# A change to a kernel

A Trainium2 kernel in raw Bass. Each change is traced through the code before it is run; then its result is given, and at the end why.

## The inputs

From the reference program:

~~~python
kernel_name = 'mk_seq_postln_d2_jaxref_r4_341c7e'
~~~

The reference program's inputs, by name, type and shape:

~~~text
L0_attn_x: float32 [4, 512, 512]
L0_attn_qk_w: float32 [512, 512]
L0_attn_vg_w: float32 [1024, 512]
L0_attn_o_w: float32 [512, 512]
L0_attn_a_w: float32 [16, 512]
L0_attn_b_w: float32 [16, 512]
L0_attn_b_bias: float32 [16]
L0_attn_beta_bias: float32 [16]
L0_attn_A_log: float32 [16]
L0_attn_dt_bias: float32 [16]
L0_attn_q_conv_w: float32 [256, 1, 4]
L0_attn_k_conv_w: float32 [256, 1, 4]
L0_attn_v_conv_w: float32 [512, 1, 4]
L0_ffn_gate_weight: float32 [8, 512]
L0_ffn_gate_up_weights: float32 [8, 704, 512]
L0_ffn_down_weights: float32 [8, 512, 352]
L0_ffn_shared_gate_up: float32 [1408, 512]
L0_ffn_shared_down: float32 [512, 704]
L1_attn_in_proj_w: float32 [2048, 512]
L1_attn_conv_w: float32 [1024, 4]
L1_attn_conv_b: float32 [1024]
L1_attn_x_proj_w: float32 [160, 1024]
L1_attn_dt_proj_w: float32 [1024, 128]
L1_attn_dt_proj_b: float32 [1024]
L1_attn_A_log: float32 [1024, 16]
L1_attn_D: float32 [1024]
L1_attn_out_proj_w: float32 [512, 1024]
L1_ffn_W_up: float32 [2048, 512]
L1_ffn_W_gate: float32 [2048, 512]
L1_ffn_W_down: float32 [512, 2048]
~~~

## The kernel

This version passes the check below. Parts that the changes do not touch are left out, as marked.

~~~python
from contextlib import ExitStack
import numpy as np
import concourse.bass as bass
from concourse import mybir
F32 = mybir.dt.float32
F32R = mybir.dt.float32r
U32 = mybir.dt.uint32
ALU = mybir.AluOpType
ACT = mybir.ActivationFunctionType
AX_X = mybir.AxisListType.X
ds = bass.ds
P = 128
B, T, D = 4, 512, 512
KT = D // P
NTOK = B * T
H, DK, DV = 16, 16, 32
CH = 16
NCH = T // CH
HG = 2
TL = HG * B
SCALE = DK ** -0.5
NQKV = 8
# ... lines 23 to 37 left out
    def link(self, ins):
        self.n += 1
        ins.then_inc(self.sem, 1)
        self.eng.wait_ge(self.sem, self.base + self.n)
STAGE = 4
def build(nc, a, out):
    ctx = ExitStack()
    with ctx:
# ... lines 46 to 75 left out
        ar = sb("arena", [P, 47104])
        def view(at, size, pat=None, **kw):
            v = ar[:, at:at + size]
            return v.rearrange(pat, **kw) if pat else v
# ... lines 80 to 92 left out
        EX = 36864
        acc = view(EX, 1024, "p (s t) -> p s t", s=2)
        qks = view(EX + 1024, 2048, "p (c t) -> p c t", c=4)
        sq = view(EX + 3072, 2048, "p (c t) -> p c t", c=4)
        gst = view(EX + 5120, 2048, "p (c t) -> p c t", c=4)
        vst = view(EX + 7168, 2048, "p (c t) -> p c t", c=4)
        rows = view(EX + 9216, 1024, "p (s t) -> p s t", s=2)
# ... lines 100 to 107 left out
        tmpA = sb("tmpA", [P, 4, 512])
        dec = sb("dec", [P, 4, TL * NCH])
        bcol, nbg, gC, dcol = (dec[:, i].rearrange("p (l c) -> p l c", l=TL) for i in range(4))
        tA = tmpA[:].rearrange("p a t -> p (a t)")
        S = tA[:, 0:512].rearrange("p (s l v) -> p s l v", s=2, l=TL)
        R = tA[:, 512:1024].rearrange("p (s l v) -> p s l v", s=2, l=TL)
        Vn = tA[:, 1024:1536].rearrange("p (s l v) -> p s l v", s=2, l=TL)
        kst = tA[:, 1536:2048].rearrange("p (g w m) -> p g w m", g=HG, w=2)
# ... lines 116 to 122 left out
        selk = const(2 * 32).rearrange("p (c h) -> p c h", c=2)
        selkT = const(2 * P).rearrange("p (c m) -> p c m", c=2)
# ... lines 125 to 130 left out
        convw = const(NQKV * 4).rearrange("p (c j) -> p c j", c=NQKV)
        hp = const(4)
        wab = const(KT * 32).rearrange("p (k m) -> p k m", k=KT)
# ... lines 134 to 137 left out
        epsc = sb("epsc", [P, 4])
# ... lines 139 to 143 left out
        negA = sb("negA", [H, 1])
        bb = sb("bb", [H, 1])
        psum = ctx.enter_context(nc.psum_tensor("psum", [P, 8, 512], F32))
        g_scr = scratch("g_scr", (B, P, 4 * T))
        v_tok = scratch("v_tok", (B, T, H * DV))
        o_fm = scratch("o_fm", (B, H * DV, T))
        m_scr = scratch("m_scr", (P, TL * T))
        t_scr = scratch("t_scr", (P, TL * T))
        names = """consts xload wload conv_mm first_ok conv_ok qs_ok g_mm g_free g_out vt_out ab_mm gt_mm gt_a gt_d
        gt_row sq_ok nrm_mm std_ok rinv_ok bc_mm bc_used ab_used dch ach pch ini kx_ok g1_mm g_ev m_out
        m_in t_out t_in v_in pt_ok kx2_ok qx_ok tx_ok ax_ok kt_mm kdx_ok ks_mm r_ok tr_mm vn_ok st_mm
        s_ok o_mm o_ok osq_ok ostd_ok og_ok ms_mm kst_ok kst_mm xl_in on2 orv y_mm x_ok ln_mean ln_c
# ... lines 156 to 161 left out
        names += [f"o_out{b}" for b in range(B)] + ["ol_in0", "ol_in1"]
        s = {n: sem(n) for n in names}
        lnsq = tmpA[:]
        lnstd = dec[:, 0:2].rearrange("p a t -> p (a t)")
# ... lines 166 to 172 stand in the diff
        gu = view(25856, 4 * GUW, "p (s w) -> p s w", s=4)
        dn = view(30464, 4 * D, "p (s w) -> p s w", s=4)
        hs = view(32512, 1024, "p (s t) -> p s t", s=2)
        hu = view(33536, 1024, "p (s t) -> p s t", s=2)
# ... lines 177 to 201 left out
        spe = tmpA[:].rearrange("p c t -> p (c t)")
# ... lines 203 to 206 left out
        tu = view(11264, 1024, "p (s t) -> p s t", s=2)
        ta = view(12288, 1024, "p (s t) -> p s t", s=2)
        bc_scr = scratch("bc_scr", (B, 2 * NS, T))
        def attn_post_sync(sp):
# ... lines 211 to 225 stand in the diff
        def ln_act(act, q):
            square_act(act, q)
            root_act(act, q)
        def square_act(act, q):
            act.wait_ge(s["ln_c"], q + 1)
            nc.scalar.activation(lnsq, x[:, :, (q % B) * T:(q % B + 1) * T], ACT.Square).then_inc(s["ln_sq"], 1)
        def root_act(act, q):
            act.wait_ge(s["ln_var"], q + 1)
            nc.scalar.activation(lnstd, psum[:, 7], ACT.Sqrt, bias=epsc[:, 1:2]).then_inc(s["ln_std"], 1)
# ... lines 235 to 237 left out
        def center_dve(dve, q):
            v = nc.vector
            xb = x[:, :, (q % B) * T:(q % B + 1) * T]
            dve.wait_ge(s["ln_mean"], q + 1)
            v.tensor_tensor(xb, xb, psum[:, 7].unsqueeze(1).broadcast_to([P, KT, T]), ALU.subtract).then_inc(s["ln_c"], 1)
        def scale_dve(dve, q):
            v = nc.vector
            xb = x[:, :, (q % B) * T:(q % B + 1) * T]
            dve.wait_ge(s["ln_std"], q + 1)
            v.reciprocal(lnrs, lnstd).then_inc(s["ln_c2"], 1)
            dve.wait_ge(s["ln_c2"], q + 1)
            v.tensor_tensor(xb, xb, lnrs.unsqueeze(1).broadcast_to([P, KT, T]), ALU.mult).then_inc(s["ln_done"], 1)
# ... lines 250 to 252 left out
        def mean_pe(pe, q):
            mm = nc.tensor.matmul
            pe.wait_ge(s["x_ok"], q + 1)
            xb = x[:, :, (q % B) * T:(q % B + 1) * T]
            for k in range(KT):
                ins = mm(psum[:, 7], onesd[:], xb[:, k], start=(k == 0), stop=(k == KT - 1))
            ins.then_inc(s["ln_mean"], 1)
        def var_pe(pe, q):
            mm = nc.tensor.matmul
            pe.wait_ge(s["ln_sq"], q + 1)
            for k in range(KT):
                ins = mm(psum[:, 7], onesd[:], lnsq[:, k], start=(k == 0), stop=(k == KT - 1))
# ... lines 265 to 286 left out
        def scan_sync(sp):
            sp.wait_ge(s["y_mm"], 2 * B)
# ... lines 289 to 336 left out
        def moe_pool(pool):
# ... lines 338 to 341 left out
            with pool.Fori(0, B * NC0 // 2) as h:
                for u in range(2):
# ... lines 344 to 346 left out
                    nc.gpsimd.tensor_tensor(hm[:, u], hs[:, u], hu[:, u], ALU.mult).then_inc(s["f_m1"], 1)
# ... lines 348 to 350 left out
                    nc.gpsimd.tensor_tensor(ha[:, u], hm[:, u], hc[:, u], ALU.mult).then_inc(s["f_act"], 1)
        def scan_pool(pool):
            for b in range(B):
                for it in range(ITS):
# ... lines 355 to 358 left out
                    for q in range(4):
                        k, j = 4 * f + q, 4 * h + 2 * (q % 2)
                        pool.wait_ge(s["red_mm"], k + 1)
                        nc.gpsimd.tensor_tensor(dB[:, q], du[:, j:j + 2],
                                                BC[:, f % 2, 0, q // 2].unsqueeze(1).broadcast_to([P, 2, T]),
                                                ALU.mult).then_inc(s["db_ok"], 1)
        def ternary_pool(pool):
            pool.sem_inc(s["t_act"], 2)
            with pool.Fori(0, B * NC1 // 2) as h:
                for u in range(2):
# ... lines 369 to 372 left out
                    nc.gpsimd.tensor_tensor(ta[:, u], ts[:, u], tu[:, u], ALU.mult).then_inc(s["t_act"], 1)
        def route_exp(act, b):
            act.wait_ge(s["rt_d"], 2 * b + 1)
            nc.scalar.activation(r_e, r_e, ACT.Exp).then_inc(s["rt_a"], 1)
# ... lines 377 to 381 left out
        def moe_act(act):
# ... lines 383 to 397 left out
            def round_x(b):
                if b >= 2:
                    act.wait_ge(s["y_mm"], B + b - 1)
# ... lines 401 to 414 left out
        def scan_act(act):
# ... lines 416 to 420 left out
            def first_tap(b, c):
# ... lines 422 to 426 left out
                nc.scalar.activation(cacc[:, c % 2], psum[:, 4 + c % 2], ACT.Identity, scale=mamc[:, c, 3:4],
                                     bias=mamc[:, c, 4:5]).then_inc(s["c_first"], 1)
# ... lines 429 to 441 left out
            def dt_in(b, c0):
                for c in (c0, c0 + 1):
                    act.wait_ge(s["dt_mm"], NDT * b + c + 1)
                    if b >= 2 and c == 0:
                        act.wait_ge(s["y_mm"], 2 * B + b - 1)
                    nc.scalar.activation(dt[:, b % 2, c], psum[:, 4 + c % 2], ACT.Identity, bias=dtb2[:, c:c + 1]).then_inc(s["dt_ok"], 1)
            def exp_half(b, h):
# ... lines 449 to 452 left out
                nc.scalar.activation(spe, spe, ACT.Exp, scale=-1.0).then_inc(s["sp_a"], 1)
            def log_half(b, h):
                act.wait_ge(s["sp_d"], 2 * b + h + 1)
                nc.scalar.activation(spu, spu, ACT.Ln).then_inc(s["sp_a"], 1)
# ... lines 457 to 528 left out
        def ternary_act(act):
# ... lines 530 to 532 left out
            for w in range(3):
                for h in range(4):
                    m = tgu[h][:, :, w] if w < 2 else tdn[h // 2][:, 4 * (h % 2):4 * (h % 2) + 4]
                    nc.scalar.activation(tg, m, ACT.Abs, accum_out=tsc[:, 4 * w + h:4 * w + h + 1]).then_inc(s["ab_ok"], 1)
# ... lines 537 to 539 left out
            def evac(n, u):
                act.wait_ge(s["t_act"], n + 1)
                act.wait_ge(s["t_g"], n + 1)
                nc.scalar.activation(ts[:, u % 2], psum[:, 4], ACT.Silu, scale=tsc[:, 15:16]).then_inc(s["t_s"], 1)
                act.wait_ge(s["t_u"], n + 1)
                nc.scalar.activation(tu[:, u % 2], psum[:, 5], ACT.Identity, scale=tsc[:, 16:17]).then_inc(s["t_up"], 1)
# ... lines 546 to 548 left out
            for b in range(B):
                act.wait_ge(s["y_mm"], 3 * B)
# ... lines 551 to 564 left out
        def route_dve(dve, b, ch):
# ... lines 566 to 571 left out
            v.tensor_tensor(r_e, r_lg, r_top[:, :, 0:1].broadcast_to([P, 4, E]), ALU.subtract).then_inc(s["rt_d"], 1)
# ... lines 573 to 581 left out
            v.tensor_tensor(r_m1, r_m0, r_inv.unsqueeze(2).broadcast_to([P, 4, E]), ALU.mult).then_inc(s["rt_d"], 1)
        def route_rest(dve, b):
# ... lines 584 to 587 left out
            v.tensor_tensor(cbl[0:E, b], psum[0:E, 6], cbh[0:E, b].bitcast(F32), ALU.subtract).then_inc(s["cl_ok"], 1)
        def residual_only(dve, q):
            xb = x[:, :, (q % B) * T:(q % B + 1) * T]
            dve.wait_ge(s["y_mm"], q + 1)
            nc.vector.tensor_tensor(xb, xb, psum[:, 0:4], ALU.add).then_inc(s["x_ok"], 1)
        def moe_dve(dve):
            v = nc.vector
            def split_gu(n, u):
# ... lines 596 to 599 left out
                v.tensor_tensor(gul[:, u % 2], gu[:, u, 0:2 * D], guh[:, u % 2, 0:2 * D].bitcast(F32),
                                ALU.subtract).then_inc(s["f_gs"], 1)
            def split_dn(n, u):
# ... lines 603 to 606 left out
                v.tensor_tensor(dnl[:, u % 2], dn[:, u], dnh[:, u % 2].bitcast(F32), ALU.subtract).then_inc(s["f_ds"], 1)
            def rest(n, u):
                dve.wait_ge(s["f_hh"], n + 1)
                v.tensor_tensor(hal[:, u % 2], ha[:, u % 2], hah[:, u % 2].bitcast(F32), ALU.subtract).then_inc(s["f_hl"], 1)
            def rest_x(b):
                dve.wait_ge(s["xh_ok"], b + 1)
                v.tensor_tensor(xl[:, b % 2], x[:, :, b * T:(b + 1) * T], xh[:, b % 2].bitcast(F32), ALU.subtract).then_inc(s["xl_ok"], 1)
# ... lines 614 to 641 left out
        def residual_dve(dve, q):
            xb = x[:, :, (q % B) * T:(q % B + 1) * T]
            dve.wait_ge(s["y_mm"], q + 1)
            nc.vector.tensor_tensor(xb, xb, psum[:, 0:4], ALU.add).then_inc(s["x_ok"], 1)
            dve.wait_ge(s["x_ok"], q + 1)
            ln_dve(dve, q)
        def scan_dve(dve):
# ... lines 649 to 661 left out
            def log1p_parts(b, h):
                dve.wait_ge(s["sp_a"], 4 * b + 2 * h + 1)
                ch.link(v.tensor_scalar(spu, spe, 1.0, None, ALU.add))
                v.scalar_tensor_tensor(out=spe, in0=spu, scalar=-1.0, in1=spe, op0=ALU.add, op1=ALU.subtract).then_inc(s["sp_d"], 1)
            def softplus(b, h):
# ... lines 667 to 670 left out
                v.scalar_tensor_tensor(out=d, in0=d, scalar=0.0, in1=spu, op0=ALU.max, op1=ALU.add).then_inc(s["sp_f"], 1)
            def times_dt(b, h):
                dve.wait_ge(s["sp_f"], 2 * b + h + 1)
                dve.wait_ge(s["c_sil"], NDT * b + 4 * h + 4)
                v.tensor_tensor(du[:, 4 * h:4 * h + 4], dt[:, b % 2, 4 * h:4 * h + 4], xs[:, b % 2, 4 * h:4 * h + 4],
                                ALU.mult).then_inc(s["du_ok"], 1)
            def scan(b, it, q):
# ... lines 678 to 680 left out
                for i in range(2):
                    v.tensor_tensor_scan(dB[:, q, i], dA[:, q % 2, i], dB[:, q, i], 0.0, ALU.mult, ALU.add).then_inc(s["sc"], 1)
                if k:
                    times_c(k - 1)
            def times_c(k):
# ... lines 686 to 689 left out
                v.tensor_tensor(dB[:, q], dB[:, q], BC[:, f % 2, 1, q // 2].unsqueeze(1).broadcast_to([P, 2, T]),
                                ALU.mult).then_inc(s["hc_ok"], 1)
            def gate(b, c):
                xc, yc = xs[:, b % 2, c], dt[:, b % 2, c]
                dve.wait_ge(s["ys_ok"], NDT * b + c + 1)
                v.scalar_tensor_tensor(out=yc, in0=xc, scalar=mamd[:, c:c + 1], in1=yc, op0=ALU.mult,
                                       op1=ALU.add).then_inc(s["y_ok"], 1)
                dve.wait_ge(s["y_ok"], NDT * b + c + 1)
                dve.wait_ge(s["z_mm"], NDT * b + c + 1)
                v.tensor_tensor(yc, yc, psum[:, 4 + c % 2], ALU.mult).then_inc(s["z_ok"], 1)
            def residual_tile(b, m):
                xb = x[:, m, b * T:(b + 1) * T]
                if m < 3:
                    dve.wait_ge(s["out_mm"], 3 * b + m + 1)
                else:
                    dve.wait_ge(s["y_mm"], 2 * B + b + 1)
                v.tensor_tensor(xb, xb, psum[:, OUT_BANK[m]], ALU.add).then_inc(s["res_ok" if m < 3 else "x_ok"], 1)
# ... lines 707 to 751 left out
        def ternary_dve(dve):
# ... lines 753 to 772 left out
            for h in range(4):
                for w in range(3):
                    quantise(w, h)
                if h == 0:
                    dve.wait_ge(s["xh_ok"], B + 1)
                    v.tensor_tensor(txl, x[:, :, 0:T], txh.bitcast(F32), ALU.subtract).then_inc(s["xl_ok"], 1)
                if h == 1:
                    scale_dve(dve, 3 * B - 1)
            def rest(n, u):
                dve.wait_ge(s["th_ok"], n + 1)
                v.tensor_tensor(tal[u], ta[:, u % 2], tah[u].bitcast(F32), ALU.subtract).then_inc(s["tl_ok"], 1)
            def residual(b):
                q = 3 * B + b
                xb = x[:, :, b * T:(b + 1) * T]
                dve.wait_ge(s["y_mm"], q + 1)
                v.scalar_tensor_tensor(out=xb, in0=psum[:, 0:4], scalar=tsc[:, 17:18], in1=xb, op0=ALU.mult,
                                       op1=ALU.add).then_inc(s["x_ok"], 1)
            for b in range(B):
                if b:
                    dve.wait_ge(s["xh_ok"], B + b + 1)
                    v.tensor_tensor(txl, x[:, :, b * T:(b + 1) * T], txh.bitcast(F32), ALU.subtract).then_inc(s["xl_ok"], 1)
# ... lines 794 to 820 left out
        def moe_pe(pe):
            mm = nc.tensor.matmul
            R = lambda v: v
            for b in range(B):
                def gate_up(n, u):
# ... lines 826 to 840 left out
                    mm(psum[:, 6], sel, cbl[0:E + 1, b], start=False, stop=True).then_inc(s["f_c"], 1)
# ... lines 842 to 871 left out
                pe.drain().then_inc(s["y_mm"], 1)
            ln_pe(pe, 2 * B - 1)
        def scan_pe(pe):
            mm = nc.tensor.matmul
# ... lines 876 to 915 left out
            def dt_tiles(b, c0):
# ... lines 917 to 920 left out
                for c in (c0, c0 + 1):
                    pe.wait_ge(s["dt_ok"], NDT * b + c + 1)
                    mm(psum[:, 4 + c % 2], dtw[:, c * P:(c + 1) * P], xdt, start=True, stop=True).then_inc(s["dt_mm"], 1)
# ... lines 924 to 938 left out
            def output(b, m, h):
# ... lines 940 to 954 left out
                if h:
                    ins.then_inc(s["cw_used"], 1)
                    pe.drain().then_inc(s["out_mm" if m < 3 else "y_mm"], 1)
# ... lines 958 to 998 left out
        def ternary_pe(pe):
            mm = nc.tensor.matmul
            pe.wait_ge(s["x_ok"], 3 * B)
            pe.wait_ge(s["ab_ok"], 12)
            mm(psum[:, 7, 0:12], onesd[:], tsc[:, 0:12], start=True, stop=True).then_inc(s["sum_mm"], 1)
# ... lines 1004 to 1006 left out
            for b in range(B):
# ... lines 1008 to 1017 left out
                for c in range(NC1):
# ... lines 1019 to 1021 left out
                    for w, done, free in ((0, "t_g", "t_s"), (1, "t_u", "t_up")):
                        pe.wait_ge(s[free], n + 1)
                        for k in range(KT):
                            wt = qgu[c // 4][:, c % 4, w, k * P:(k + 1) * P]
                            mm(psum[:, 4 + w], wt, txh[:, k], start=(k == 0), stop=False)
                            ins = mm(psum[:, 4 + w], wt, txl[:, k], start=False, stop=(k == KT - 1))
# ... lines 1028 to 1038 left out
                pe.drain().then_inc(s["y_mm"], 1)
            ln_pe(pe, 4 * B - 1)
        @block.sync
        def _(sp):
# ... lines 1043 to 1047 left out
            for b in range(B):
                sp.wait_ge(s["g_free"], 2 + 8 * b + 4)
                sp.dma_start(g_scr[b], gst.rearrange("p c t -> p (c t)")).then_inc(s["g_out"], 16)
                sp.wait_ge(s["g_free"], 2 + 8 * b + 8)
                sp.dma_start(v_tok[b].rearrange("(t p) c -> p t c", p=P), vtok).then_inc(s["vt_out"], 16)
# ... lines 1053 to 1060 left out
            sp.wait_ge(s["vt_out"], 16 * B)
            sp.wait_ge(s["pt_ok"], 1)
            for hg in range(HG):
                for h in range(8):
                    c = (hg * 8 + h) * DV
                    sp.dma_start(V16[16 * h:16 * h + 16, hg],
# ... lines 1067 to 1084 left out
        def _(pool):
            ch = Chain(pool, s["pch"])
            nc.gpsimd.memset(epsc[:, 0:1], EPS_L2).then_inc(s["ini"], 1)
            nc.gpsimd.memset(epsc[:, 1:2], EPS_LN).then_inc(s["ini"], 1)
            nc.gpsimd.memset(epsc[:, 2:3], EPS_RMS).then_inc(s["ini"], 1)
            nc.gpsimd.memset(onesd[:], 1.0 / D).then_inc(s["ini"], 1)
            pool.wait_ge(s["consts"], 16)
            pool.wait_ge(s["bc_used"], 4 + 4 * B)
            def expand(dst, src, i, done):
                nc.gpsimd.tensor_tensor(dst.rearrange("p l (h j) -> p l h j", h=8),
                                        src[:, :, ds(i * CH, CH)].unsqueeze(2).broadcast_to([P, TL, 8, CH]),
                                        bmask.unsqueeze(1).unsqueeze(3).broadcast_to([P, TL, 8, CH]),
                                        ALU.mult).then_inc(done, 1)
            with pool.Fori(0, NCH // 2) as half:
                for u in range(2):
# ... lines 1100 to 1109 left out
            for b in range(B):
                u = b % 2
                pool.wait_ge(s[f"ol_in{u}"], 32 * (b // 2 + 1))
                nc.gpsimd.tensor_tensor(gl[:, u], gl[:, u], ot[:, u], ALU.mult).then_inc(s["og_ok"], 1)
# ... lines 1114 to 1120 left out
        def _(act):
            ch = Chain(act, s["ach"])
            act.wait_ge(s["ini"], 4)
            act.sem_inc(s["o_ok"], 2)
            act.wait_ge(s["consts"], 16)
            act.sem_inc(s["g_free"], 2)
            ch.link(nc.scalar.activation(small[0:H, 0:1], hp[0:H, 3:4], ACT.Exp))
# ... lines 1128 to 1133 stand in the diff
                        act.wait_ge(s["conv_mm"], NQKV * b + c + 1)
                        if c >= 2 or b:
# ... lines 1136 to 1149 stand in the diff
                if b:
                    act.wait_ge(s["vt_out"], 16 * b)
                for i in range(4):
# ... lines 1153 to 1176 stand in the diff
                    act.wait_ge(s["ks_mm"], c + u + 1)
                    act.wait_ge(s["o_ok"], c + u + 2)
                    nc.scalar.copy(kst, psum[:, 2 * u:2 * u + 2, 0:2 * P].rearrange("p g (w m) -> p g w m", w=2)).then_inc(s["kst_ok"], 1)
                    act.wait_ge(s["tr_mm"], c + u + 1)
                    nc.scalar.copy(Vn[:, u], psum[:, 6, 256:512].rearrange("p (l v) -> p l v", l=TL)).then_inc(s["vn_ok"], 1)
            def o_square(b):
# ... lines 1183 to 1185 left out
                nc.scalar.activation(osq, ot[:, b % 2], ACT.Square).then_inc(s["osq_ok"], 1)
            def o_root(b):
                if b:
                    act.wait_ge(s["on2"], 4 * b)
                for j in range(4):
                    act.wait_ge(s["ms_mm"], 4 * b + j + 1)
                    nc.scalar.activation(ostd[:, j], psum[:, 4 + j % 2], ACT.Sqrt, bias=epsc[:, 2:3]).then_inc(s["ostd_ok"], 1)
            o_square(0)
            o_root(0)
# ... lines 1195 to 1205 stand in the diff
            route_exp(act, B - 1)
            route_out(act, B - 1)
            if STAGE >= 2:
                moe_act(act)
            if STAGE >= 3:
                scan_act(act)
            if STAGE >= 4:
                ternary_act(act)
        @block.vector
# ... lines 1215 to 1220 stand in the diff
            dve.sem_inc(s["f_ds"], 4)
            dve.sem_inc(s["f_hl"], 2)
            dve.sem_inc(s["tl_ok"], 2)
            dve.sem_inc(s["bc_used"], 4)
            dve.sem_inc(s["ab_used"], 2)
            dve.sem_inc(s["g_ev"], 2)
            dve.sem_inc(s["kdx_ok"], 1)
            for b in range(B):
                for c in range(NQKV):
                    dve.wait_ge(s["first_ok"], NQKV * b + c + 1)
                    o = acc[:, c % 2]
                    ps = psum[:, 6 + c % 2]
                    for j in (1, 2, 3):
                        ins = v.scalar_tensor_tensor(out=o[:, j:], in0=ps[:, 0:T - j], scalar=convw[:, c, 3 - j:4 - j],
                                                     in1=o[:, j:], op0=ALU.mult, op1=ALU.add)
# ... lines 1236 to 1255 stand in the diff
                    v.scalar_tensor_tensor(out=dst, in0=qks[:, i], scalar=SCALE if i < 2 else 1.0,
                                           in1=psum[:, (i + 1) % 2], op0=ALU.mult, op1=ALU.mult).then_inc(s["bc_used"], 1)
                dve.wait_ge(s["bc_used"], 4 + 4 * (b + 1))
                for hg in range(HG):
                    l = hg * B + b
                    dve.wait_ge(s["ab_mm"], 2 * b + hg + 1)
                    pa, pb = psum[:, 2], psum[:, 3]
                    a0, a1, gm, t3 = (tmpA[:, i] for i in range(4))
                    ch.link(v.tensor_tensor(a0, pa, smask, ALU.mult))
                    ch.link(v.tensor_tensor(a1, pa, a0, ALU.subtract))
                    ch.link(v.tensor_tensor_scan(LT[:, l], a0, delta, 0.0, ALU.mult, ALU.add))
                    ch.link(v.tensor_tensor_scan(gm, a0, a1, 0.0, ALU.mult, ALU.add))
                    ch.link(v.tensor_tensor(QT[:, l], KQ[:, 1, l], gm, ALU.mult))
                    ch.link(v.tensor_tensor(t3, gm, delta, ALU.mult))
                    c3 = "p (c i) -> p c i"
                    ch.link(v.tensor_reduce(nbg[:, l], t3.rearrange(c3, i=CH), AX_X, ALU.add))
                    ch.link(v.tensor_tensor(t3, pb, delta, ALU.mult))
                    ch.link(v.tensor_reduce(bcol[:, l], t3.rearrange(c3, i=CH), AX_X, ALU.add))
                    ch.link(v.scalar_tensor_tensor(out=nbg[:, l], in0=nbg[:, l], scalar=-1.0, in1=bcol[:, l],
                                                   op0=ALU.mult, op1=ALU.mult))
                    ch.link(v.tensor_tensor(LTB[:, l], LT[:, l], delta, ALU.subtract))
                    ch.link(v.tensor_copy(gC[:, l], gm.rearrange(c3, i=CH)[:, :, CH - 1]))
                    ch.link(v.tensor_copy(dcol[:, l], LT[:, l].rearrange(c3, i=CH)[:, :, CH - 1]))
                    v.tensor_tensor(LTB[:, l], LTB[:, l], pb, ALU.mult).then_inc(s["ab_used"], 1)
            dve.wait_ge(s["ab_used"], 2 + 2 * B)
            with dve.Fori(0, NCH // 2) as half:
                for u in range(2):
# ... lines 1283 to 1285 left out
                    v.tensor_tensor(MT[:, :, ds((c + u) * CH, CH)], g[:, :, 0:CH], LTB[:, :, ds((c + u) * CH, CH)], ALU.mult)
                    v.tensor_tensor(AT[:, :, ds((c + u) * CH, CH)], g[:, :, CH:2 * CH], LT[:, :, ds((c + u) * CH, CH)],
                                    ALU.mult).then_inc(s["g_ev"], 1)
            dve.wait_ge(s["g_out"], 16 * B)
            dve.wait_ge(s["vt_out"], 16 * B)
            ch.link(v.tensor_copy(PT, dl16.unsqueeze(2).broadcast_to([P, CH, 2 * TL, CH])))
            dve.wait_ge(s["m_in"], 128)
            for i in range(1, CH):
                t = ptmp[:, 0:2 * TL * i * i].rearrange("p (l j m) -> p l j m", l=2 * TL, j=i)
                ch.link(v.tensor_tensor(t, PT[:, 0:i, :, 0:i].rearrange("p j l m -> p l j m"),
                                        PM[:, 0:i, :, i].rearrange("p m l -> p l m").unsqueeze(2).broadcast_to([P, 2 * TL, i, i]),
                                        ALU.mult))
                ch.link(v.tensor_reduce(PT[:, 0:i, :, i].rearrange("p j l -> p l j"), t, AX_X, ALU.add, negate=True))
            dve.sem_inc(s["pt_ok"], 1)
            dve.wait_ge(s["v_in"], 256)
            ch.link(v.tensor_tensor(V, V, bcol.unsqueeze(3).broadcast_to([P, TL, NCH, DV]), ALU.mult))
            dve.wait_ge(s["t_in"], 16)
            def expand(dst, src, i, done):
                v.tensor_tensor(dst.rearrange("p l (h j) -> p l h j", h=8),
                                src[:, :, ds(i * CH, CH)].unsqueeze(2).broadcast_to([P, TL, 8, CH]),
                                bmask.unsqueeze(1).unsqueeze(3).broadcast_to([P, TL, 8, CH]), ALU.mult).then_inc(done, 1)
            v.memset(S[:, 0], 0.0).then_inc(s["s_ok"], 1)
            with dve.Fori(0, NCH // 2) as half:
                for u in range(2):
# ... lines 1310 to 1316 left out
                    v.tensor_tensor(R[:, u], p1, nbg[:, :, ds(i, 1)].broadcast_to([P, TL, DV]), ALU.mult).then_inc(s["dvx"], 1)
                    dve.wait_ge(s["dvx"], 2 * i + 1)
                    v.tensor_tensor(R[:, u], R[:, u], V[:, :, ds(i, 1), :].rearrange("p l o v -> p l (o v)"), ALU.add).then_inc(s["r_ok"], 1)
                    dve.wait_ge(s["kt_mm"], 2 + i + 1)
                    v.tensor_tensor(KDX[:, u], psum[:, 4:6].rearrange("p s (l m) -> p (s l) m", m=P),
                                    dcol[:, :, ds(i, 1)].broadcast_to([P, TL, P]), ALU.mult).then_inc(s["kdx_ok"], 1)
                    dve.wait_ge(s["s_ok"], i + 1)
                    v.tensor_tensor(S[:, 1 - u], S[:, u], gC[:, :, ds(i, 1)].broadcast_to([P, TL, DV]), ALU.mult).then_inc(s["dvx"], 1)
                    dve.wait_ge(s["dvx"], 2 * i + 2)
                    dve.wait_ge(s["st_mm"], i + 1)
                    v.tensor_tensor(S[:, 1 - u], S[:, 1 - u], psum[:, 7, 0:256].rearrange("p (l v) -> p l v", l=TL),
                                    ALU.add).then_inc(s["s_ok"], 1)
                    dve.wait_ge(s["o_mm"], 2 + i + 1)
                    v.tensor_tensor(O[:, :, :, ds(i * CH, CH)], kst[:, :, 1].rearrange("p g (h i) -> p g h i", h=8),
# ... lines 1331 to 1352 stand in the diff
            route_dve(dve, B - 1, ch)
            route_rest(dve, B - 1)
            if STAGE >= 2:
                moe_dve(dve)
# ... lines 1357 to 1361 left out
        def _(pe):
            mm = nc.tensor.matmul
# ... lines 1364 to 1374 left out
            for b in range(B):
                pe.wait_ge(s["xload"], 64)
                xb = xin[:, :, b * T:(b + 1) * T]
                def proj(c, bank, done):
# ... lines 1379 to 1419 stand in the diff
                    pe.wait_ge(s["kx_ok"], c + u + 1)
                    pe.wait_ge(s["g_ev"], c + u + 1)
                    for l in range(TL):
                        ins = mm(psum[:, u, l * 32:(l + 1) * 32], KX[:, u, l], KQ[:, :, l, ds((c + u) * CH, CH)], start=True, stop=True)
                    ins.then_inc(s["g1_mm"], 1)
            with pe.Fori(0, NCH // 2) as half:
                for u in range(2):
# ... lines 1427 to 1432 left out
                    for l in range(TL):
                        q = DV * (l % B)
                        ins = mm(psum[q:q + DV, 2 * u + l // B, 0:2 * P], S[:, u, l], KQX[:, u, l].rearrange("p w m -> p (w m)"),
# ... lines 1436 to 1445 left out
                    for g in range(HG):
# ... lines 1447 to 1451 left out
                    for l in range(TL):
                        ins = mm(psum[:, 6, 256 + l * DV:256 + (l + 1) * DV], TX[:, u, l], R[:, u, l], start=True, stop=True)
# ... lines 1454 to 1456 left out
                    for l in range(TL):
                        ins = mm(psum[:, 7, l * DV:(l + 1) * DV], KDX[:, u, l], Vn[:, u, l], start=True, stop=True)
                    ins.then_inc(s["st_mm"], 1)
                    pe.wait_ge(s["ax_ok"], i + 1)
                    for l in range(TL):
                        q = DV * (l % B)
                        ins = mm(psum[q:q + DV, 6, l // B * P:(l // B + 1) * P], Vn[:, u, l], AX_[:, u, l], start=True, stop=True)
                    ins.then_inc(s["o_mm"], 1)
            def mean_squares(b):
                pe.wait_ge(s["osq_ok"], b + 1)
                if b == 0:
                    pe.wait_ge(s["kdx_ok"], 1 + NCH)
                for j in range(4):
                    if 4 * b + j >= 2:
                        pe.wait_ge(s["ostd_ok"], 4 * b + j - 1)
# ... lines 1472 to 1490 stand in the diff
            logits_pe(pe, B - 1)
            weights_pe(pe, B - 1)
            if STAGE >= 2:
# ... lines 1494 to 1498 left out
def kernel(**inp):
# ... lines 1500 to 1512 left out
    selk = np.zeros((P, 2, 32), f)
    selkT = np.zeros((P, 2, P), f)
    for c in range(2):
        for h in range(8):
            selk[16 * h:16 * h + 16, c, 8 * c + h] = 1
            for r in (0, 32):
                selkT[r + 8 * c + h, c, 16 * h:16 * h + 16] = 1
# ... lines 1520 to 1526 left out
    convw = conv.reshape(NQKV, P, 4).transpose(1, 0, 2)
    hp = np.zeros((P, 4), f)
    for i, n in enumerate(("L0_attn_dt_bias", "L0_attn_b_bias", "L0_attn_beta_bias", "L0_attn_A_log")):
        hp[:H, i] = g[n]
# ... lines 1531 to 1534 left out
    cst = np.concatenate([flat(np.ascontiguousarray(v)) for v in (
        np.eye(P, dtype=f), selk, selkT, bones, delta, smask, bmask, dl16, iota8, convw, hp,
        lhs(np.concatenate([g["L0_attn_a_w"], g["L0_attn_b_w"]])), lhs(g["L0_ffn_gate_weight"]), mamc, mamd, malog)], axis=1)
    arrays = {
# ... lines 1539 to 1541 left out
        "wo": lhs(g["L0_attn_o_w"]),
# ... lines 1543 to 1586 left out
~~~

## The check

Each version is built for the chip and then run in the instruction-level simulator with its race detector on. The run must end, and the outputs must be finite and agree with the reference within bounds. A version can fail by a data race, a semaphore race, a deadlock, NaN or inf, wrong values, a read of memory that it has not written, or a refusal by the build. The simulator fills memory that was never written with NaN and refuses most reads of bytes that still belong to an earlier tile.

## Change 1, to the kernel above

~~~diff
--- before.py
+++ after.py
@@ -166,7 +166,6 @@
         lnrs = dec[:, 2:4].rearrange("p a t -> p (a t)")
         ot = view(37888, 4096, "p (s k t) -> p s k t", s=2, k=KT)
         gl = view(41984, 4096, "p (s k t) -> p s k t", s=2, k=KT)
-        on = view(32512, 2048, "p (k t) -> p k t", k=KT)
         osq = view(34560, 2048, "p (k t) -> p k t", k=KT)
         ostd = view(20480, 2048, "p (k t) -> p k t", k=KT)
         wo = view(23808, 2048, "p (k m) -> p k m", k=KT)
@@ -211,15 +210,16 @@
             for b in range(B):
                 sp.dma_start(o_fm[b].rearrange("(g v) t -> v g t", v=DV),
                              O[DV * b:DV * b + DV].rearrange("p g h t -> p (g h) t")).then_inc(s[f"o_out{b}"], 16)
-            sp.dma_start(x, a["x"]).then_inc(s["xl_in"], 16)
-            sp.dma_start(wo, a["wo"]).then_inc(s["xl_in"], 16)
             for b in range(B):
                 u = b % 2
                 if b >= 2:
-                    sp.wait_ge(s["on2"], 4 * (b - 1))
+                    sp.wait_ge(s["y_mm"], b - 1)
                 sp.wait_ge(s[f"o_out{b}"], 16)
                 sp.dma_start(ot[:, u], o_fm[b].rearrange("(k p) t -> p k t", p=P)).then_inc(s[f"ol_in{u}"], 16)
                 sp.dma_start(gl[:, u].rearrange("p k t -> p (k t)"), g_scr[b]).then_inc(s[f"ol_in{u}"], 16)
+                if b == 0:
+                    sp.dma_start(wo, a["wo"]).then_inc(s["xl_in"], 16)
+                    sp.dma_start(x, a["x"]).then_inc(s["xl_in"], 16)
             if STAGE == 1:
                 sp.wait_ge(s["ln_done"], B)
                 sp.dma_start(out, x).then_inc(s["out_done"], 16)
@@ -1128,6 +1128,7 @@
             ch.link(nc.scalar.mul(negA[:], small[0:H, 0:1], -1.0))
             ch.link(nc.scalar.activation(bb[:], hp[0:H, 1:2], ACT.Identity, bias=hp[0:H, 2:3]))
             rw = rows[0:H]
+            gt = [gst[0:H, i] for i in range(4)]
             for b in range(B):
                 for c in range(NQKV + 1):
                     if c < NQKV:
@@ -1136,14 +1137,35 @@
                             act.wait_ge(s["qs_ok"], NQKV * b + c - 1)
                         nc.scalar.activation(acc[:, c % 2], psum[:, 6 + c % 2], ACT.Identity,
                                              scale=convw[:, c, 3:4]).then_inc(s["first_ok"], 1)
+                    if c == 2:
+                        act.wait_ge(s["gt_mm"], b + 1)
+                        if b:
+                            act.wait_ge(s["g_out"], 16 * b)
+                            act.wait_ge(s["ab_mm"], 2 * b)
+                        ch.link(nc.scalar.activation(rw[:, 1], psum[0:H, 3], ACT.Sigmoid, bias=bb[:]))
+                        ch.link(nc.scalar.activation(gt[0], psum[0:H, 2], ACT.Identity, bias=hp[0:H, 0:1]))
+                        ch.link(nc.scalar.activation(gt[1], gt[0], ACT.Abs))
+                        nc.scalar.activation(gt[1], gt[1], ACT.Exp, scale=-1.0).then_inc(s["gt_a"], 1)
+                    if c == 3:
+                        act.wait_ge(s["gt_d"], 2 * b + 1)
+                        nc.scalar.activation(gt[3], gt[2], ACT.Ln).then_inc(s["gt_a"], 1)
                     if c:
                         if c == 1 and b:
                             act.wait_ge(s["bc_used"], 4 + 4 * b)
                         act.wait_ge(s["conv_ok"], 2 + NQKV * b + c)
                         dst = qks[:, c - 1] if c <= 4 else vst[:, c - 5]
                         nc.scalar.activation(dst, acc[:, (c - 1) % 2], ACT.Silu).then_inc(s["qs_ok"], 1)
-                if b:
-                    act.wait_ge(s["g_out"], 16 * b)
+                    if c == 4:
+                        act.wait_ge(s["qs_ok"], NQKV * b + 4)
+                        nc.scalar.activation(sq, qks, ACT.Square).then_inc(s["sq_ok"], 1)
+                    if c == 5:
+                        act.wait_ge(s["gt_d"], 2 * b + 2)
+                        nc.scalar.activation(rw[:, 0], gt[0], ACT.Exp, scale=negA[:]).then_inc(s["gt_row"], 1)
+                    if c == 6:
+                        act.wait_ge(s["nrm_mm"], b + 1)
+                        if b:
+                            act.wait_ge(s["ab_used"], 2 + 2 * b)
+                        nc.scalar.activation(tmpA[0:64, 3], psum[0:64, 0], ACT.Sqrt, bias=epsc[0:64, 0:1]).then_inc(s["std_ok"], 1)
                 for i in range(4):
                     act.wait_ge(s["g_mm"], 8 * b + i + 1)
                     nc.scalar.activation(gst[:, i], psum[:, 4 + i % 2], ACT.Silu).then_inc(s["g_free"], 1)
@@ -1153,24 +1175,6 @@
                     act.wait_ge(s["g_mm"], 8 * b + 4 + i + 1)
                     nc.scalar.copy(vtok[:, :, i * P:(i + 1) * P],
                                    psum[:, 4 + i % 2].rearrange("p (t c) -> p t c", t=4)).then_inc(s["g_free"], 1)
-                act.wait_ge(s["qs_ok"], NQKV * (b + 1))
-                nc.scalar.activation(sq, qks, ACT.Square).then_inc(s["sq_ok"], 1)
-                act.wait_ge(s["gt_mm"], b + 1)
-                if b:
-                    act.wait_ge(s["ab_mm"], 2 * b)
-                t0, t1 = tmpA[0:H, 0], tmpA[0:H, 1]
-                if b:
-                    act.wait_ge(s["ab_used"], 2 + 2 * b)
-                ch.link(nc.scalar.activation(rw[:, 1], psum[0:H, 3], ACT.Sigmoid, bias=bb[:]))
-                ch.link(nc.scalar.activation(t0, psum[0:H, 2], ACT.Identity, bias=hp[0:H, 0:1]))
-                ch.link(nc.scalar.activation(t1, t0, ACT.Abs))
-                nc.scalar.activation(t1, t1, ACT.Exp, scale=-1.0).then_inc(s["gt_a"], 1)
-                act.wait_ge(s["gt_d"], 2 * b + 1)
-                nc.scalar.activation(tmpA[0:H, 3], tmpA[0:H, 2], ACT.Ln).then_inc(s["gt_a"], 1)
-                act.wait_ge(s["gt_d"], 2 * b + 2)
-                nc.scalar.activation(rw[:, 0], t0, ACT.Exp, scale=negA[:]).then_inc(s["gt_row"], 1)
-                act.wait_ge(s["nrm_mm"], b + 1)
-                nc.scalar.activation(tmpA[0:64, 3], psum[0:64, 0], ACT.Sqrt, bias=epsc[0:64, 0:1]).then_inc(s["std_ok"], 1)
             with act.Fori(0, NCH // 2) as half:
                 for u in range(2):
                     c = 2 * half
@@ -1195,11 +1199,10 @@
             for b in range(B):
                 if b + 1 < B:
                     o_square(b + 1)
+                    o_root(b + 1)
                 if b:
                     route_exp(act, b - 1)
                 square_act(act, b)
-                if b + 1 < B:
-                    o_root(b + 1)
                 if b:
                     route_out(act, b - 1)
                 root_act(act, b)
@@ -1215,6 +1218,7 @@
         def _(dve):
             ch = Chain(dve, s["dch"])
             v = nc.vector
+            gt = [gst[0:H, i] for i in range(4)]
             dve.wait_ge(s["consts"], 16)
             dve.sem_inc(s["conv_ok"], 2)
             dve.sem_inc(s["f_gs"], 4)
@@ -1236,20 +1240,20 @@
                         if j < 3:
                             ch.link(ins)
                     ins.then_inc(s["conv_ok"], 1)
-                e, uu, ln = tmpA[0:H, 1], tmpA[0:H, 2], tmpA[0:H, 3]
-                dve.wait_ge(s["gt_a"], 2 * b + 1)
-                if b:
-                    dve.wait_ge(s["rinv_ok"], b)
-                v.tensor_scalar(uu, e, 1.0, None, ALU.add).then_inc(s["gt_d"], 1)
-                dve.wait_ge(s["gt_d"], 2 * b + 1)
-                ch.link(v.scalar_tensor_tensor(out=e, in0=uu, scalar=-1.0, in1=e, op0=ALU.add, op1=ALU.subtract))
-                dve.wait_ge(s["gt_a"], 2 * b + 2)
-                ch.link(v.tensor_tensor(ln, ln, e, ALU.subtract))
-                v.scalar_tensor_tensor(out=tmpA[0:H, 0], in0=tmpA[0:H, 0], scalar=0.0, in1=ln, op0=ALU.max,
-                                       op1=ALU.add).then_inc(s["gt_d"], 1)
-                ch.link(v.tensor_scalar(rows[0:H, 1], rows[0:H, 1], 2.0, None, ALU.mult))
-                dve.wait_ge(s["std_ok"], b + 1)
-                v.reciprocal(tmpA[0:64, 2], tmpA[0:64, 3]).then_inc(s["rinv_ok"], 1)
+                    if c == 1:
+                        dve.wait_ge(s["gt_a"], 2 * b + 1)
+                        v.tensor_scalar(gt[2], gt[1], 1.0, None, ALU.add).then_inc(s["gt_d"], 1)
+                        dve.wait_ge(s["gt_d"], 2 * b + 1)
+                        ch.link(v.scalar_tensor_tensor(out=gt[1], in0=gt[2], scalar=-1.0, in1=gt[1], op0=ALU.add, op1=ALU.subtract))
+                    if c == 2:
+                        dve.wait_ge(s["gt_a"], 2 * b + 2)
+                        ch.link(v.tensor_tensor(gt[3], gt[3], gt[1], ALU.subtract))
+                        v.scalar_tensor_tensor(out=gt[0], in0=gt[0], scalar=0.0, in1=gt[3], op0=ALU.max,
+                                               op1=ALU.add).then_inc(s["gt_d"], 1)
+                        ch.link(v.tensor_scalar(rows[0:H, 1], rows[0:H, 1], 2.0, None, ALU.mult))
+                    if c == 5:
+                        dve.wait_ge(s["std_ok"], b + 1)
+                        v.reciprocal(tmpA[0:64, 2], tmpA[0:64, 3]).then_inc(s["rinv_ok"], 1)
                 for i in range(4):
                     dve.wait_ge(s["bc_mm"], 4 * b + i + 1)
                     dst = KQ[:, 1 - i // 2, (i % 2) * B + b]
@@ -1331,22 +1335,21 @@
                                     psum[:, 6, 0:256].rearrange("p (g h i) -> p g h i", g=HG, h=8), ALU.add).then_inc(s["o_ok"], 1)
             def gated(b):
                 dve.wait_ge(s["og_ok"], b + 1)
-                if b:
-                    dve.wait_ge(s["y_mm"], b)
                 for j in range(4):
                     dve.wait_ge(s["ostd_ok"], 4 * b + j + 1)
                     v.reciprocal(ostd[:, j], ostd[:, j]).then_inc(s["orv"], 1)
                     dve.wait_ge(s["orv"], 4 * b + j + 1)
-                    v.tensor_tensor(on[:, j], ostd[:, j], gl[:, b % 2, j], ALU.mult).then_inc(s["on2"], 1)
+                    v.tensor_tensor(ot[:, b % 2, j], ostd[:, j], gl[:, b % 2, j], ALU.mult).then_inc(s["on2"], 1)
             gated(0)
-            dve.wait_ge(s["xl_in"], 32)
-            for b in range(B):
+            for b in range(B):
+                if b + 1 < B:
+                    gated(b + 1)
+                if b == 0:
+                    dve.wait_ge(s["xl_in"], 32)
                 residual_only(dve, b)
                 if b:
                     route_dve(dve, b - 1, ch)
                 center_dve(dve, b)
-                if b + 1 < B:
-                    gated(b + 1)
                 if b:
                     route_rest(dve, b - 1)
                 scale_dve(dve, b)
@@ -1379,41 +1382,46 @@
                     for k in range(KT):
                         ins = mm(psum[:, bank], wproj[:, c, k], xb[:, k], start=(k == 0), stop=(k == KT - 1))
                     ins.then_inc(done, 1)
+                def spread(hg):
+                    if hg == 0:
+                        pe.wait_ge(s["gt_row"], b + 1)
+                    else:
+                        pe.wait_ge(s["ab_used"], 2 + 2 * b + 1)
+                    mm(psum[:, 2], selkT[0:H, hg], rows[0:H, 0], start=True, stop=True)
+                    mm(psum[:, 3], selkT[0:H, hg], rows[0:H, 1], start=True, stop=True).then_inc(s["ab_mm"], 1)
                 for c in range(NQKV):
                     pe.wait_ge(s["conv_ok"], NQKV * b + c + 1)
                     proj(c, 6 + c % 2, s["conv_mm"])
+                    if c == 1:
+                        pe.wait_ge(s["ab_used"], 2 + 2 * b)
+                        for w in range(2):
+                            for k in range(KT):
+                                ins = mm(psum[0:H, 2 + w], wab[:, k, w * H:(w + 1) * H], xb[:, k], start=(k == 0), stop=(k == KT - 1))
+                        ins.then_inc(s["gt_mm"], 1)
+                    if c == 5:
+                        pe.wait_ge(s["sq_ok"], b + 1)
+                        pe.wait_ge(s["bc_used"], 4 + 4 * b)
+                        for i in range(4):
+                            ins = mm(psum[32 * (i // 2):32 * (i // 2) + 32, 0], selk[:, i % 2], sq[:, i], start=(i % 2 == 0), stop=(i % 2 == 1))
+                        ins.then_inc(s["nrm_mm"], 1)
+                pe.wait_ge(s["rinv_ok"], b + 1)
+                for i in range(4):
+                    if i >= 2:
+                        pe.wait_ge(s["bc_used"], 4 + 4 * b + i - 1)
+                    r = 32 * (i // 2)
+                    mm(psum[:, (i + 1) % 2], selkT[r:r + 32, i % 2], tmpA[r:r + 32, 2], start=True, stop=True).then_inc(s["bc_mm"], 1)
+                spread(0)
                 for i in range(4):
                     pe.wait_ge(s["g_free"], 8 * b + i + 1)
                     proj(NQKV + i, 4 + i % 2, s["g_mm"])
-                pe.wait_ge(s["ab_used"], 2 + 2 * b)
-                for w in range(2):
-                    for k in range(KT):
-                        ins = mm(psum[0:H, 2 + w], wab[:, k, w * H:(w + 1) * H], xb[:, k], start=(k == 0), stop=(k == KT - 1))
-                ins.then_inc(s["gt_mm"], 1)
+                    if i == 2:
+                        spread(1)
                 for i in range(4):
                     pe.wait_ge(s["g_free"], 8 * b + 4 + i + 1)
                     pe.wait_ge(s["qs_ok"], NQKV * b + 4 + i + 1)
                     for t in range(KT):
                         ins = nc.tensor.transpose(psum[:, 4 + i % 2, t * P:(t + 1) * P], vst[:, i, t * P:(t + 1) * P], ident)
                     ins.then_inc(s["g_mm"], 1)
-                pe.wait_ge(s["sq_ok"], b + 1)
-                pe.wait_ge(s["bc_used"], 4 + 4 * b)
-                for i in range(4):
-                    ins = mm(psum[32 * (i // 2):32 * (i // 2) + 32, 0], selk[:, i % 2], sq[:, i], start=(i % 2 == 0), stop=(i % 2 == 1))
-                ins.then_inc(s["nrm_mm"], 1)
-                pe.wait_ge(s["rinv_ok"], b + 1)
-                for i in range(4):
-                    if i >= 2:
-                        pe.wait_ge(s["bc_used"], 4 + 4 * b + i - 1)
-                    r = 32 * (i // 2)
-                    mm(psum[:, (i + 1) % 2], selkT[r:r + 32, i % 2], tmpA[r:r + 32, 2], start=True, stop=True).then_inc(s["bc_mm"], 1)
-                pe.wait_ge(s["gt_row"], b + 1)
-                pe.wait_ge(s["bc_used"], 4 + 4 * (b + 1))
-                for hg in range(HG):
-                    if hg:
-                        pe.wait_ge(s["ab_used"], 2 + 2 * b + 1)
-                    mm(psum[:, 2], selkT[0:H, hg], rows[0:H, 0], start=True, stop=True)
-                    mm(psum[:, 3], selkT[0:H, hg], rows[0:H, 1], start=True, stop=True).then_inc(s["ab_mm"], 1)
             with pe.Fori(0, NCH // 2) as half:
                 for u in range(2):
                     c = 2 * half
@@ -1472,19 +1480,19 @@
                     mm(psum[:, 4 + j % 2], bones, osq[:, j], start=True, stop=True).then_inc(s["ms_mm"], 1)
             mean_squares(0)
             for b in range(B):
+                if b + 1 < B:
+                    mean_squares(b + 1)
                 pe.wait_ge(s["on2"], 4 * (b + 1))
                 pe.wait_ge(s["xl_in"], 32)
                 if b:
                     pe.wait_ge(s["x_ok"], b)
                 for m in range(KT):
                     for k in range(KT):
-                        ins = mm(psum[:, m], wo[:, k, m * P:(m + 1) * P], on[:, k], start=(k == 0), stop=(k == KT - 1))
+                        ins = mm(psum[:, m], wo[:, k, m * P:(m + 1) * P], ot[:, b % 2, k], start=(k == 0), stop=(k == KT - 1))
                 ins.then_inc(s["y_mm"], 1)
                 if b:
                     logits_pe(pe, b - 1)
                 mean_pe(pe, b)
-                if b + 1 < B:
-                    mean_squares(b + 1)
                 if b:
                     weights_pe(pe, b - 1)
                 var_pe(pe, b)
~~~

### Trace

1. The hunks, in order.
 - View `on` (arena 32512..34560) is removed.
 - SP: the `x` and `wo` loads move behind the b=0 loads of `ot`/`gl`. The reload wait becomes `y_mm >= b-1`.
 - ACT: `gt` is four 16-partition rows in `gst`. The gate, square and sqrt work moves into the conv loop at c=2..6. The `g_out` wait moves to c==2, and the old tail is removed.
 - ACT, normalisation: `o_root(b+1)` now directly follows `o_square(b+1)`.
 - DVE: softplus steps move to c=1 and c=2, the reciprocal to c=5, and the `rinv_ok` wait goes.
 - DVE: `gated` writes `ot[:, b % 2, j]`, loses its `y_mm` wait, and runs before `residual_only(b)`.
 - PE: `gt_mm` (banks 2, 3) at c==1, `nrm_mm` (bank 0) at c==5, then the `bc_mm` matmuls, `spread(0)`, the g projections with `spread(1)` after i==2, then transposes.
 - PE, normalisation: `mean_squares(b+1)` precedes the output projection, which reads `ot`.

2. Does the new conv interleaving deadlock at b=0? `conv_ok` starts at 2.
 - PE c=0 and c=1 need 1 and 2, so both go. `gt_mm` needs `ab_used >= 2`, which `dve.sem_inc(s["ab_used"], 2)` gives.
 - DVE c=0 gives `conv_ok`=3, so PE c=2 gives `conv_mm`=3.
 - DVE c=1 gives `conv_ok`=4 before it waits `gt_a >= 1`. ACT c=2 needs `conv_mm` 3, `qs_ok` 1 and `gt_mm` 1, all reachable, and gives `gt_a`=1.
 - DVE gives `gt_d`=1, then c=2 gives `conv_ok`=5 and waits `gt_a >= 2`. ACT c=3 needs `conv_mm` 4 (PE c=3 wants `conv_ok` 4) and `gt_d` 1, so it delivers.
 No cycle so far.

3. The later trips of that loop.
 - ACT c=4 silus tile 3 at `conv_ok` 6 (DVE c=3), then squares at `qs_ok >= 4`. PE c=5 gets `sq_ok`, and `bc_used >= 4` holds from the initial increment.
 - ACT c=5 needs `gt_d` 2, given at DVE c=2.
 - ACT c=6 needs `conv_mm` 7, for which PE wants `conv_ok` 7, given by DVE c=4. It then needs `nrm_mm` 1.
 - DVE c=5 increments `conv_ok` to 8 before waiting `std_ok`, so PE c=7 is not held.
 - PE then waits `rinv_ok` 1. At i=2 it waits `bc_used >= 5`, which DVE reaches after conv 7; ACT's `first_ok` 8 depends only on `conv_mm` 8, already issued.
 The chain closes.

4. Trip b=1, and b=3 likewise. PE c==1 waits `ab_used >= 4`: both hg passes of b=0, whose `ab_mm` 1 and 2 PE issued earlier. ACT c==1 waits `bc_used >= 8`, again earlier work. ACT c==2 waits `g_out >= 16`, whose DMA follows `g_free >= 6`, given by b=0's four gate silus. For b=3 the numbers are `ab_used` 8, `bc_used` 16, `g_out` 48, all from b=2. None asks for current-trip work.

5. Are the `gst` scratch rows safe? The old contents are being read by the `g_scr[b-1]` DMA, and the first gate write comes after `act.wait_ge(s["g_out"], 16 * b)`. Within the trip each row is handed over through `ch.link`, `gt_a` or `gt_d`. The real silu overwrites `gst[:, 0]` after `g_mm >= 8b+1`. PE issues that projection after `spread(0)`, which waited `gt_row`, so ACT's last read of `gt[0]` has completed. DVE's reads completed before `gt_d` 2b+2, which ACT waited on. Every byte of each row is then rewritten before `g_free` lets the store run.

6. Can `spread(0)` read `rows[0:H, 1]` before DVE doubles it? `gt_d` is incremented before the doubling, so `gt_row` alone does not cover it. However, PE executes `pe.wait_ge(s["rinv_ok"], b + 1)` first. The reciprocal at c==5 comes after `ch.link(v.tensor_scalar(rows[0:H, 1], ...))`, whose link waits for completion. That closes it. ACT's rewrite of the rows waits `ab_mm >= 2b`, both spreads of the previous trip.

7. `tmpA`. Sqrt writes `tmpA[0:64, 3]` after `ab_used >= 2+2b`, so t3 of b-1 is finished. The reciprocal writes slot 2, whose PE readers of b-1 were covered by the `bc_mm` waits. DVE's new a0, a1, gm and t3 follow all four `bc_mm` waits and `ab_mm`, so PE's slot-2 reads and the slot-3 read are over.

8. `sq` and `qks`. Square at c==4 overwrites `sq` after ACT's own `nrm_mm >= b` wait in the previous trip. `qks` is rewritten after `bc_used >= 4+4b`. DVE's read of `qks` follows `bc_mm`, which goes back through `rinv_ok`, `std_ok` and the `qs_ok` wait.

9. PSUM banks. Gate logits in banks 2 and 3 follow `ab_used`, and ACT's reads end before `gt_row`. `spread(1)` follows `ab_used >= 2+2b+1`. Bank 0: nrm follows `bc_used`; bc i=0 writes bank 1, and i=1 writes bank 0 after `rinv_ok`, so after the sqrt read. The dropped `bc_used >= 4+4(b+1)` wait guarded no bank that the spreads write. After the last trip the first use of banks 0 and 1 waits `kx_ok`, from a pool that waited `bc_used >= 4 + 4 * B`.

10. Does `wab` exist in SBUF at the earlier PE read? It is part of the constants. DVE waits `consts` before `dve.sem_inc(s["conv_ok"], 2)`, and PE c=0 waits `conv_ok >= 1`, so it does.

11. In-place `ot`. Its readers are ACT's square and the pool product. `gated(b)` waits `og_ok >= b+1` for the pool. It waits `ostd_ok >= 4b+j+1` for the square, through `ms_mm` and `osq_ok`. PE reads `ot` after `on2 >= 4(b+1)`. The reload for b=2 waits `y_mm >= 1`, b=3 waits `y_mm >= 2`: exactly the projection that read that slot. `gl`'s DVE read is behind `on2`, which PE waited on before `y_mm`. `gated(b+1)` writes the other slot while PE reads slot b%2.

12. Deadlock in the normalisation.
 - b=0: DVE `gated(1)` needs ACT `o_root(1)` (`on2 >= 4`, from `gated(0)`), which needs PE `mean_squares(1)`, now ahead of y(0). ACT and PE give these without y(0).
 - b=1: `gated(2)` needs the load behind `y_mm` 1, which PE gave in trip 0. PE's `mean_squares(2)` waits `osq_ok` 3 from ACT trip 1, after `root_act(0)`, which needs only trip-0 work. `route_exp(0)` then waits for `route_dve(0)`, which follows `gated(2)` and `residual_only(1)`; PE reaches y(1) and the logits without ACT's exp.
 - b=2 has the same form with `y_mm` 2. At b=3 no `gated` remains.

13. Could router matmuls share banks 4 and 5 with the moved `mean_squares`? The bodies of `logits_pe` and `weights_pe` are left out. The printed router read is `psum[0:E, 6]`. In the earlier order `mean_squares(b+1)` followed the logits with no wait covering `route_dve`'s read, so logits in bank 4 or 5 would already have raced. `osq`'s reuse wait (1183-1185) is left out too, but the square/matmul pairing is unchanged.

14. SP order. `x` and `wo` are only loaded later. Both consumers wait `xl_in >= 32`, the sum of both DMAs, so completion order is immaterial. The Trainium skill's page on DMA says only the full count proves data landed, and every wait here uses full counts.

15. Weighing: no fault follows from the printed lines. The riskiest new access is the in-place write of `ot` with its reload, closed by `sp.wait_ge(s["y_mm"], b - 1)` and PE's `on2` wait. Next is the doubled `rows`, closed by the `rinv_ok` wait. The remaining risk sits in router and buffer lines left out. The forecast is a pass.

Verdict before the run: it passes the check (chance of passing: 88 in 100).

### Result

The version failed with a data race.

~~~text
RaceCondition: Single-core race (core 0)
WRITE(arena) without proper synchronization with prior op READ(arena) which is Activation instruction #122, but this WRITE is only synchronized with Activation instructions through #121.
Prior Instruction I-1749 : ACT Activation wait:S[conv_ok]>=33 out=[dt.float32@arena_set+45056:[[47104, 128], [1, 512]]] in=[dt.float32@arena_set+36864:[[47104, 128], [1, 512]], 0, 1, 0] func=ActivationFunctionType.Silu  update:S[qs_ok]++1
Current Instruction I-742 :  PL TensorTensor out=[dt.float32@arena_set+36864:[[47104, 128], [256, 8], [1, 128]]] in=[dt.float32@arena_set:R[Pool_tmp_747][[47104, 128], [512, 8], [0, 8], [1, 16]], dt.float32@cst_set+1600:[[2252, 128], [0, 8], [1, 8], [0, 16]]] op=AluOpType.mult  update:S[kx_ok]++1
~~~

## Trying a fix

The pool's `kx_ok` product, instruction I-742, writes the arena from 36864, where `acc[:, 0]` lies. It is not ordered after ACT #122, I-1749: the Silu at b=3, c=7 (2 + 24 + 7 = 33) reading `acc[:, 0]`. ACT #121 is likely the tap before it, covered through `first_ok`. The pool waits only `bc_used`. Before the change, `sq_ok` followed all Silus and `vtok` copies, so `bc_used` covered them. The change moves square to c == 4 and Sqrt to c == 6; `bc_used` then proves nothing about Silus at c=7 and c=8 or later copies. The pool must wait for ACT's final step: `g_free` starts at 2 and gains 8 per batch. Waiting `qs_ok` would cover `acc`, but not the last reads of banks 4 and 5.

~~~diff
--- before.py
+++ after.py
@@ -1091,4 +1091,5 @@
             pool.wait_ge(s["consts"], 16)
             pool.wait_ge(s["bc_used"], 4 + 4 * B)
+            pool.wait_ge(s["g_free"], 2 + 8 * B)
             def expand(dst, src, i, done):
                 nc.gpsimd.tensor_tensor(dst.rearrange("p l (h j) -> p l h j", h=8),
~~~

The last `g_free` increment comes from ACT's last `vtok` copy, after both late Silus, and brings the count to 34, exactly 2 + 8 * B. Neither that copy nor PE's transposes wait on the pool, so no cycle appears. PE's `kx_ok` wait carries the order onward to banks 4 and 5. The remaining risk is another overlap in left-out views, or router banks against the moved `mean_squares`, which this first race hid. Chance of passing: 77 in 100.

The patched version passed the check.

The pass confirms that ordering Pool behind `g_free` closes the race; the patched version was not run on a chip. The fault is cured, with more order than the named race needs: "must wait for ACT's final step" overstates, since `qs_ok` at 32 would order both late Silus. That banks 4 and 5 need the rest is a guess at left-out waits, tested by no run. Given up is Pool's overlap with the last trip's gate Silus, transposes and `vtok` copies.

## Why change 1 failed

The deciding rule is in the Trainium skill's architecture page: engines run independently, and unsynchronised access to one memory is a real hazard. Before the change, ACT's wait `qs_ok >= NQKV * (b + 1)` ahead of `sq` put every `acc` read ahead of the norm chain that ends in `bc_used`. A chip could corrupt `vst`, though this was not run.

The trace in hindsight. No step visited Pool's arena writes. Step 9 came closest: it cited "a pool that waited `bc_used >= 4 + 4 * B`", but only to protect banks 0 and 1. For those banks the count does suffice; the step did not ask what else the next phase writes behind that wait. `EX = 36864` and the `acc` view were printed, so following `bc_used` back through `rinv_ok` to `std_ok` would have shown two `acc` reads left outside it. That Pool's output starts at 36864 was not printed before the run, but a phase-reuse arena and a lone `bc_used` wait made the question due.

Step 3 is wrong that `first_ok` 8 depends only on `conv_mm` 8: that tap also waits `qs_ok` 6, whose Silu needs `conv_ok` 8. DVE c=5 gives that count before it waits `std_ok`, so the step's result stands. Step 15's pass falls with the omission. The counts in steps 2 to 4 recount correctly.

To carry over. When a change moves a producer earlier on its engine, take each wait elsewhere that relied on its semaphore to mean the phase was over, and list the reads and writes now issued after it that no other wait covers, above all where the next phase reuses the same arena.
